# A change to a kernel

A Trainium2 kernel in raw Bass. Each change is traced through the code before it is run; then its result is given, and at the end why.

## The inputs

From the reference program:

~~~python
kernel_name = 'mk_adj_preln_d2_adj_r2_8cb5dd'
_drawn_inputs = setup_inputs
def setup_inputs(seed: int=0):
    np.random.seed(seed)
    _w = jnp.asarray
    def _rec_inputs():
        import jax
        import jax.numpy as jnp
        _gk = jax.random.key(seed)
        x = -9.806e-05 + 1 * jax.random.normal(jax.random.fold_in(_gk, 1), (4096, 64), jnp.float32)
        _a = jax.random.bernoulli(jax.random.fold_in(_gk, 2), 0.00390625, (4096, 4096))
        _a = jnp.logical_or(_a, jnp.swapaxes(_a, -1, -2))
        _a = jnp.logical_or(_a, jnp.eye(4096, dtype=bool))
        adj = _a.astype(jnp.int32)
        return (x, adj)
    x, adj = _rec_inputs()
    def _L0_gnn_setup():
        import jax, jax.numpy as jnp
        import numpy as np
        ALPHA = 0.2
        NEG_BIG = -9000000000000000.0
        key = jax.random.key(seed)
        k1, k2, k3, k4, k5 = jax.random.split(key, 5)
        N, M, F_in, F_out = (4096, 4096, 64, 64)
        item_embs = jax.random.normal(k1, (N, F_in), dtype=jnp.float32)
        entity_embs = jax.random.normal(k2, (M, F_in), dtype=jnp.float32)
        adj = jax.random.randint(k3, (N, M), 0, 2, dtype=jnp.int32)
        W = jax.random.normal(k4, (F_in, F_out), dtype=jnp.float32)
        a = jax.random.normal(k5, (2 * F_out, 1), dtype=jnp.float32)
        return {'item_embs': item_embs, 'entity_embs': entity_embs, 'adj': adj, 'W': W, 'a': a}
    _L0_gnn_all = _L0_gnn_setup()
    _L0_gnn_in = {k: v for k, v in _L0_gnn_all.items() if k in ('entity_embs', 'W', 'a')}
    del _L0_gnn_all
    def _L1_gnn_setup():
        import jax, jax.numpy as jnp
        import numpy as np
        N = 8192
        D = 64
        key = jax.random.key(seed)
        k1, k2, k3 = jax.random.split(key, 3)
        x = jax.random.normal(k1, (N, D), dtype=jnp.float32)
        adj_mat = jax.random.randint(k2, (N, N), 0, 2, dtype=jnp.int32)
        U = jax.random.normal(k3, (D, D), dtype=jnp.float32)
        return {'x': x, 'adj_mat': adj_mat, 'U': U}
    _L1_gnn_all = _L1_gnn_setup()
    _L1_gnn_in = {k: v for k, v in _L1_gnn_all.items() if k in ('U',)}
    del _L1_gnn_all
    return {'x': x, 'adj': adj, 'L0_gnn_entity_embs': _L0_gnn_in['entity_embs'], 'L0_gnn_W': _L0_gnn_in['W'], 'L0_gnn_a': _L0_gnn_in['a'], 'L1_gnn_U': _L1_gnn_in['U']}
def setup_inputs(seed=0):
    import zlib
    import numpy as np
    out = dict(_drawn_inputs(seed))
    spreads = {}
    factors = {}
    for name, (base, spread) in spreads.items():
        noise = np.random.default_rng([zlib.crc32(name.encode()), seed]).standard_normal(out[name].shape)
        drawn = base * np.exp(spread * noise) if base else spread * noise
        out[name] = jnp.asarray(drawn.astype(out[name].dtype))
    for name, factor in factors.items():
        out[name] = (out[name] * factor).astype(out[name].dtype)
    return out
~~~

## The kernel

This version passes the check below.

~~~python
from contextlib import ExitStack
import concourse.bass as bass
from concourse import mybir
def graph_layers_kernel(nc: bass.Bass, x, adj, V, W, a, U, out):
    fp32, fp16, bf16 = mybir.dt.float32, mybir.dt.float16, mybir.dt.bfloat16
    ALU = mybir.AluOpType
    ACT = mybir.ActivationFunctionType
    AX = mybir.AxisListType
    P = 128
    N, D = x.shape
    M = V.shape[0]
    NB = N // P
    NC = M // P
    G = 4
    NG = NC // G
    E = D + 1
    CB = 512 // E
    NSUM = -(-NB // CB)
    CLOSE, GATHER = 3, 4
    UNROLL = 6
    LOOPS = (NB - GATHER) // UNROLL
    AHEAD = 2
    BODY = NB - AHEAD - LOOPS * UNROLL
    SLOPE = 0.2
    MASKED = -float(2 ** 53)
    EPS = 1e-5
    H2SCALE = 4096.0
    QUARTER = M // 4
    ADJ_SLOTS, W_SLOTS, PT_SLOTS, T_BANKS = 6, 3, 4, 2
    EXP_AT, ELU_AT = (0, 2, 4, 6), 3
    PARTS = 4
    PB = NB // PARTS
    LN1_AT = (None, 3, 4, 5)
    LN1_OPS, LN1_VAR = 10, 6
    adj_blocks = adj.rearrange("(k p) m -> p k m", p=P)
    x_view = x.rearrange("(k p) d -> p k d", p=P)
    v_view = V.rearrange("(c p) d -> p c d", p=P)
    out_view = out.rearrange("(k p) d -> p k d", p=P)
    ctx = ExitStack()
    with ctx:
        def sb(name, shape, dt=fp32):
            return ctx.enter_context(nc.sbuf_tensor(name, shape, dt))
        def sem(name):
            return ctx.enter_context(nc.semaphore(name))
        adj_ring = [sb(f"adj{i}", [P, M], bf16) for i in range(ADJ_SLOTS)]
        w = [sb(f"w{i}", [P, M]) for i in range(W_SLOTS)]
        mask = sb("mask", [P, M], bf16)
        t_row = sb("t_row", [P, M])
        t_low = sb("t_low", [P, M])
        pt = sb("pt", [P, PT_SLOTS, G * P])
        ident = sb("ident", [P, P])
        x_sb = sb("x_sb", [P, NB, D])
        h1 = sb("h1", [P, NB, D])
        x1 = sb("x1", [P, NB, D])
        ve = sb("ve", [P, NC, E])
        vt = w[1][0:D, :].rearrange("p (g c) -> p g c", g=NG)
        work = x1
        w_sb = sb("w_sb", [D, D])
        u_sb = sb("u_sb", [P, P])
        a_sb = sb("a_sb", [D, 2])
        a_rep = sb("a_rep", [D, 2, P])
        wt = sb("wt", [D, D])
        ut = sb("ut", [P, P])
        wa1_row = sb("wa1_row", [P, D])
        wa2_rep = sb("wa2_rep", [D, P])
        s_high = sb("s_high", [P, NB])
        mean1 = sb("mean1", [P, NB])
        var1 = sb("var1", [P, NB])
        rstd1 = sb("rstd1", [P, NB])
        tmp1 = sb("tmp1", [P, NB])
        w_max = sb("w_max", [P, 1])
        neg_max = sb("neg_max", [P, 2])
        rden = sb("rden", [P, 1])
        hp = sb("hp", [P, D])
        x1_now = sb("x1_now", [P, D])
        hp_low = sb("hp_low", [P, D])
        hp_exp = sb("hp_exp", [P, D])
        hp_pos = sb("hp_pos", [P, D])
        elu = sb("elu", [P, D])
        stats = sb("stats", [P, 6])
        mv = sb("mv", [P, 2])
        var_eps = sb("var_eps", [P, 1])
        rstd2 = sb("rstd2", [P, 2])
        minus_half = sb("minus_half", [P, PB])
        h2s = sb("h2s", [P, D])
        h2c = sb("h2c", [P, D])
        h2hi = sb("h2hi", [P, 2, E], fp16)
        h2lo = sb("h2lo", [P, 2, D], fp16)
        rdeg = sb("rdeg", [P, NB])
        agg = w[2][:, 0:NB * D].rearrange("p (k d) -> p k d", d=D)
        aggt = w[0][:, 0:NB // 2 * P].rearrange("p (g c) -> p g c", g=PARTS)
        fin = h1
        sums = [ctx.enter_context(nc.psum_tensor(f"sums{i}", [P, 512], fp32)) for i in range(NSUM)]
        tb = [ctx.enter_context(nc.psum_tensor(f"tb{i}", [P, 512], fp32)) for i in range(T_BANKS)]
        att = ctx.enter_context(nc.psum_tensor("att", [P, 512], fp32))
        end_banks = [tb[0], tb[1], att, tb[0]]
        v_banks = [*sums, att, *tb]
        adj_in = [sem(f"adj_in{i}") for i in range(ADJ_SLOTS)]
        wa_in, u_in, out_stored = sem("wa_in"), sem("u_in"), sem("out_stored")
        v_in = [sem(f"v_in{i}") for i in range(PARTS)]
        x_in = [sem(f"x_in{i}") for i in range(PARTS)]
        u_zero = sem("u_zero")
        consts = sem("consts")
        a_repeated = sem("a_repeated")
        w_turned = sem("w_turned")
        w_copied = sem("w_copied")
        wa_made = sem("wa_made")
        wa_copied = sem("wa_copied")
        v_turned = sem("v_turned")
        v_copied = sem("v_copied")
        t_made = sem("t_made")
        t_copied = sem("t_copied")
        t_low_done = sem("t_low_done")
        ln1 = sem("ln1")
        rstd1_done = sem("rstd1_done")
        mask_done = sem("mask_done")
        leaky_done = sem("leaky_done")
        w_done = sem("w_done")
        max_neg = sem("max_neg")
        exp_w = sem("exp_w")
        transposed = sem("transposed")
        weights = sem("weights")
        attended = sem("attended")
        rden_done = sem("rden_done")
        hp_done = sem("hp_done")
        low_done = sem("low_done")
        pos_done = sem("pos_done")
        exp_done = sem("exp_done")
        sum_done = sem("sum_done")
        elu_done = sem("elu_done")
        x1_done = sem("x1_done")
        x1_kept = sem("x1_kept")
        stats_done = sem("stats_done")
        mv_done = sem("mv_done")
        eps_done = sem("eps_done")
        pow_done = sem("pow_done")
        rstd_done = sem("rstd_done")
        norm_done = sem("norm_done")
        relu_done = sem("relu_done")
        hi_done = sem("hi_done")
        lo_done = sem("lo_done")
        gathered = sem("gathered")
        rdeg_done = sem("rdeg_done")
        agg_done = sem("agg_done")
        agg_turned = sem("agg_turned")
        aggt_copied = sem("aggt_copied")
        product_done = sem("product_done")
        fin_done = sem("fin_done")
        block = ctx.enter_context(nc.Block())
        def run_steps(engine, step):
            for k in range(BODY):
                step(k, k, 0)
            with engine.Fori(0, LOOPS) as it:
                for u in range(UNROLL):
                    step(it * UNROLL + (BODY + u), BODY + u, it)
            for k in range(BODY + LOOPS * UNROLL, NB + GATHER):
                step(k, k, 0)
        def wait_all(engine, ready, *pairs):
            for _, value in pairs:
                if not isinstance(value, int):
                    engine.compute_val(value)
            engine.wait_ge(*ready)
            for semaphore, value in pairs:
                engine.wait_ge(semaphore, value)
        def live(s, lag):
            return lag <= s < NB + lag
        def at(tensor, q):
            return tensor[:, bass.ds(q, 1), :].rearrange("p o d -> p (o d)")
        @block.sync
        def _(sp):
            sp.dma_start(w_sb[:, :], W[:, :]).then_inc(wa_in, 16)
            with nc.allow_non_contiguous_dma(reason="2 x 64 numbers"):
                sp.dma_start(a_sb[:, :], a.rearrange("(h d) o -> d (h o)", h=2)).then_inc(wa_in, 16)
            for i in range(PARTS):
                chunks = slice(i * NC // PARTS, (i + 1) * NC // PARTS)
                sp.dma_start(ve[:, chunks, 0:D], v_view[:, chunks, :]).then_inc(v_in[i], 16)
                if i == 0:
                    sp.wait_ge(u_zero, 1)
                    for h in range(2):
                        sp.dma_start(u_sb[h * D:(h + 1) * D, h * D:(h + 1) * D], U[:, :]).then_inc(u_in, 16)
            for i in range(PARTS):
                rows = slice(i * PB, (i + 1) * PB)
                sp.wait_ge(fin_done, i + 1)
                sp.dma_start(out_view[:, rows, :], fin[:, rows, :]).then_inc(out_stored, 16)
            sp.wait_ge(out_stored, 16 * PARTS)
        @block.gpsimd
        def _(pool):
            def load(k, s):
                if s >= ADJ_SLOTS:
                    pool.wait_ge(gathered, k - (ADJ_SLOTS - 1))
                pool.dma_start(adj_ring[s % ADJ_SLOTS][:, :],
                               adj_blocks[:, bass.ds(k, 1), :].rearrange("p o m -> p (o m)"))\
                    .then_inc(adj_in[s % ADJ_SLOTS], 16)
            nc.gpsimd.memset(ident[:, :], 0.0).then_inc(consts, 1)
            pool.wait_ge(consts, 1)
            nc.gpsimd.affine_select(out=ident[:, :], in_=ident[:, :], compare_op=ALU.not_equal, fill=1.0,
                                    base=0, pattern=[[-1, P]], channel_multiplier=1).then_inc(consts, 1)
            for k in range(AHEAD):
                load(k, k)
            nc.gpsimd.memset(ve[:, :, D:E], 1.0).then_inc(consts, 1)
            nc.gpsimd.memset(h2hi[:, :, D:E], H2SCALE).then_inc(consts, 1)
            nc.gpsimd.memset(minus_half[:, :], -0.5).then_inc(consts, 1)
            pool.wait_ge(consts, 5)
            def wait(*pairs):
                wait_all(pool, (consts, 5), *pairs)
            def rstd1_part(i):
                part = slice(i * PB, (i + 1) * PB)
                pool.wait_ge(consts, 5)
                pool.wait_ge(ln1, i * LN1_OPS + LN1_VAR)
                nc.gpsimd.tensor_tensor(rstd1[:, part], var1[:, part], minus_half[:, :], ALU.pow).then_inc(rstd1_done, 1)
            rstd1_part(0)
            def residual(q, s):
                wait((hp_done, q + 1), *[(exp_done, q)] * (s >= 1))
                nc.gpsimd.tensor_scalar(hp_low[:, :], hp[:, :], 0.0, None, ALU.min).then_inc(low_done, 1)
                wait(*[(x1_done, q)] * (s >= 1))
                nc.gpsimd.tensor_scalar(hp_pos[:, :], hp[:, :], 0.0, None, ALU.max).then_inc(pos_done, 1)
                wait((exp_done, q + 1), (pos_done, q + 1))
                nc.gpsimd.tensor_tensor(elu[:, :], hp_exp[:, :], hp_pos[:, :], ALU.add).then_inc(sum_done, 1)
                wait((sum_done, q + 1))
                nc.gpsimd.tensor_scalar(hp_pos[:, :], elu[:, :], -1.0, None, ALU.add).then_inc(elu_done, 1)
                wait((elu_done, q + 1), *[(x1_kept, q), (norm_done, q)] * (s >= 1))
                nc.gpsimd.tensor_tensor(x1_now[:, :], hp_pos[:, :], at(x_sb, q), ALU.add).then_inc(x1_done, 1)
                wait((x1_done, q + 1))
                nc.gpsimd.tensor_copy(at(x1, q), x1_now[:, :]).then_inc(x1_kept, 1)
            def normalise(q, s):
                wait((mv_done, q + 1))
                nc.gpsimd.tensor_scalar(var_eps[:, :], mv[:, 1:2], EPS, None, ALU.add).then_inc(eps_done, 1)
                wait((eps_done, q + 1))
                nc.gpsimd.tensor_tensor(rstd2[:, 0:1], var_eps[:, :], minus_half[:, 0:1], ALU.pow).then_inc(pow_done, 1)
                wait((pow_done, q + 1))
                nc.gpsimd.tensor_scalar(rstd2[:, 1:2], rstd2[:, 0:1], H2SCALE, None, ALU.mult).then_inc(rstd_done, 1)
                wait((rstd_done, q + 1), *[(relu_done, q)] * (s >= 1))
                nc.gpsimd.tensor_scalar(h2c[:, :], x1_now[:, :], mv[:, 0:1], rstd2[:, 1:2],
                                        ALU.subtract, ALU.mult).then_inc(norm_done, 1)
                wait((norm_done, q + 1), *[(hi_done, q), (lo_done, q)] * (s >= 1))
                nc.gpsimd.tensor_scalar(h2s[:, :], h2c[:, :], 0.0, None, ALU.max).then_inc(relu_done, 1)
                wait((relu_done, q + 1), *[(gathered, q - 1)] * (s >= 2))
                nc.gpsimd.tensor_copy(h2hi[:, s % 2, 0:D], h2s[:, :]).then_inc(hi_done, 1)
                wait((hi_done, q + 1))
                nc.gpsimd.tensor_tensor(h2lo[:, s % 2, :], h2s[:, :], h2hi[:, s % 2, 0:D], ALU.subtract)\
                    .then_inc(lo_done, 1)
            def step(k, s, turn):
                if live(s, CLOSE):
                    residual(k - CLOSE, s - CLOSE)
                    normalise(k - CLOSE, s - CLOSE)
                if s in LN1_AT:
                    rstd1_part(LN1_AT.index(s))
                if s + AHEAD < NB:
                    load(k + AHEAD, s + AHEAD)
            run_steps(pool, step)
        @block.scalar
        def _(act):
            for i in range(PARTS):
                rows = slice(i * PB, (i + 1) * PB)
                act.dma_start(x_sb[:, rows, :], x_view[:, rows, :]).then_inc(x_in[i], 16)
            act.wait_ge(wa_in, 32)
            for h in range(2):
                nc.scalar.activation(a_rep[:, h, :], a_sb[:, h:h + 1].to_broadcast([D, P]), ACT.Copy)\
                    .then_inc(a_repeated, 1)
            act.wait_ge(w_turned, 1)
            nc.scalar.activation(wt[:, :], tb[0][0:D, 0:D], ACT.Copy).then_inc(w_copied, 1)
            act.wait_ge(wa_made, 1)
            nc.scalar.activation(wa1_row[:, :], tb[1][:, 0:D], ACT.Copy).then_inc(wa_copied, 1)
            nc.scalar.activation(wa2_rep[:, :], tb[1][0:D, P:2 * P], ACT.Copy).then_inc(wa_copied, 1)
            nc.scalar.activation(ut[:, :], tb[1][:, 2 * P:3 * P], ACT.Copy).then_inc(wa_copied, 1)
            for g in range(NG):
                act.wait_ge(v_turned, g + 1)
                nc.scalar.activation(vt[:, g, :], v_banks[g][0:D, :], ACT.Copy).then_inc(v_copied, 1)
            for g in range(NG):
                act.wait_ge(t_made, g + 1)
                nc.scalar.activation(t_row[:, g * 512:(g + 1) * 512], v_banks[g][:, :], ACT.Copy).then_inc(t_copied, 1)
            def exponentials(q, s, part):
                quarter = w[s % W_SLOTS][:, part * QUARTER:(part + 1) * QUARTER]
                act.wait_ge(w_done, q + 1)
                act.wait_ge(max_neg, q + 1)
                nc.scalar.activation(quarter, quarter, ACT.Exp, bias=neg_max[:, s % 2:s % 2 + 1]).then_inc(exp_w, 1)
            def evacuate(q, s, g):
                act.wait_ge(transposed, q * NG + (g + 1))
                if s * NG + g >= PT_SLOTS:
                    act.wait_ge(attended, q * NG + (g + 1 - PT_SLOTS))
                nc.scalar.activation(pt[:, g % PT_SLOTS, :], tb[g % T_BANKS][:, :], ACT.Copy).then_inc(weights, 1)
            def elu_exp(q, s):
                act.wait_ge(low_done, q + 1)
                if s >= 1:
                    act.wait_ge(sum_done, q)
                nc.scalar.activation(hp_exp[:, :], hp_low[:, :], ACT.Exp).then_inc(exp_done, 1)
            def step(k, s, turn):
                for g in range(NG):
                    if live(s, 1) and g in EXP_AT:
                        exponentials(k - 1, s - 1, EXP_AT.index(g))
                    if live(s, CLOSE) and g == ELU_AT:
                        elu_exp(k - CLOSE, s - CLOSE)
                    if live(s, 2):
                        evacuate(k - 2, s - 2, g)
            run_steps(act, step)
            for g in range(PARTS):
                act.wait_ge(agg_turned, g + 1)
                nc.scalar.activation(aggt[:, g, :], end_banks[g][:, :], ACT.Copy).then_inc(aggt_copied, 1)
        @block.vector
        def _(dve):
            n = [0]
            def chain(instruction):
                n[0] += 1
                instruction.then_inc(ln1, 1)
                dve.wait_ge(ln1, n[0])
            def normalise_part(i):
                part = slice(i * PB, (i + 1) * PB)
                xp, hh, ww = x_sb[:, part, :], h1[:, part, :], work[:, part, :]
                mean, var, tmp, rstd = mean1[:, part], var1[:, part], tmp1[:, part], rstd1[:, part]
                def wide(col):
                    return col.unsqueeze(2).to_broadcast([P, PB, D])
                dve.wait_ge(x_in[i], 16)
                chain(nc.vector.tensor_reduce(mean, xp, AX.X, ALU.add))
                chain(nc.vector.tensor_scalar(mean, mean, 1.0 / D, None, ALU.mult))
                chain(nc.vector.tensor_tensor(hh, xp, wide(mean), ALU.subtract))
                chain(nc.vector.tensor_tensor(ww, hh, hh, ALU.mult))
                chain(nc.vector.tensor_reduce(tmp, ww, AX.X, ALU.add))
                chain(nc.vector.tensor_scalar(var, tmp, 1.0 / D, EPS, ALU.mult, ALU.add))
                assert n[0] == i * LN1_OPS + LN1_VAR
                dve.wait_ge(rstd1_done, i + 1)
                chain(nc.vector.scalar_tensor_tensor(out=hh, in0=hh, scalar=0.0, in1=wide(rstd), op0=ALU.max, op1=ALU.mult))
                dve.wait_ge(wa_copied, 3)
                chain(nc.vector.tensor_tensor(ww, hh, wa1_row[:, :].unsqueeze(1).to_broadcast([P, PB, D]), ALU.mult))
                chain(nc.vector.tensor_reduce(tmp, ww, AX.X, ALU.add))
                chain(nc.vector.tensor_scalar(s_high[:, part], tmp, 1.0 - SLOPE, None, ALU.mult))
            nc.vector.memset(u_sb[:, :], 0.0).then_inc(u_zero, 1)
            normalise_part(0)
            for g in range(NG):
                dve.wait_ge(t_copied, g + 1)
                part = slice(g * 512, (g + 1) * 512)
                nc.vector.tensor_scalar(t_low[:, part], t_row[:, part], SLOPE, None, ALU.mult).then_inc(t_low_done, 1)
            def make_mask(k, s, turn):
                dve.wait_ge(adj_in[s % ADJ_SLOTS], turn * 16 + 16 * (s // ADJ_SLOTS + 1))
                if s >= 1:
                    dve.wait_ge(w_done, k)
                nc.vector.tensor_scalar(mask[:, :], adj_ring[s % ADJ_SLOTS][:, :], 0.0, MASKED, ALU.is_le, ALU.mult)\
                    .then_inc(mask_done, 1)
            def leaky(k, s):
                dve.wait_ge(t_low_done, NG)
                if s >= W_SLOTS:
                    dve.wait_ge(transposed, (k - (W_SLOTS - 1)) * NG)
                nc.vector.scalar_tensor_tensor(out=w[s % W_SLOTS][:, :], in0=t_row[:, :],
                                               scalar=s_high[:, bass.ds(k, 1)], in1=t_low[:, :],
                                               op0=ALU.add, op1=ALU.max).then_inc(leaky_done, 1)
            def add_mask(k, s):
                wait_all(dve, (t_copied, NG), (mask_done, k + 1), (leaky_done, k + 1), *[(max_neg, k)] * (s >= 1))
                nc.vector.tensor_tensor_reduce(
                    out=w[s % W_SLOTS][:, :], in0=mask[:, :], in1=w[s % W_SLOTS][:, :], scale=1.0,
                    scalar=-3.0e38, op0=ALU.add, op1=ALU.max, accum_out=w_max[:, :]).then_inc(w_done, 1)
            def negate(k, s):
                dve.wait_ge(w_done, k + 1)
                if s >= 2:
                    dve.wait_ge(exp_w, 4 * (k - 1))
                nc.vector.tensor_scalar(neg_max[:, s % 2:s % 2 + 1], w_max[:, :], -1.0, None, ALU.mult)\
                    .then_inc(max_neg, 1)
            def divide(q, s):
                dve.wait_ge(attended, q * NG + NG)
                nc.vector.reciprocal(rden[:, :], att[:, D:E]).then_inc(rden_done, 1)
                dve.wait_ge(rden_done, q + 1)
                if s >= 1:
                    dve.wait_ge(pos_done, q)
                nc.vector.scalar_tensor_tensor(out=hp[:, :], in0=att[:, 0:D], scalar=rden[:, 0:1], in1=at(h1, q),
                                               op0=ALU.mult, op1=ALU.add).then_inc(hp_done, 1)
            def statistics(q, s):
                dve.wait_ge(x1_done, q + 1)
                nc.vector.bn_stats(stats[:, :], x1_now[:, :]).then_inc(stats_done, 1)
                dve.wait_ge(x_in[0], 16)
                dve.wait_ge(stats_done, q + 1)
                if s >= 1:
                    dve.wait_ge(norm_done, q)
                nc.vector.bn_aggr(mv[:, :], stats[:, :]).then_inc(mv_done, 1)
            def step(k, s, turn):
                if live(s, CLOSE):
                    divide(k - CLOSE, s - CLOSE)
                if live(s, 0):
                    make_mask(k, s, turn)
                    leaky(k, s)
                if live(s, CLOSE):
                    statistics(k - CLOSE, s - CLOSE)
                if live(s, 0):
                    add_mask(k, s)
                    negate(k, s)
                if s in LN1_AT:
                    normalise_part(LN1_AT.index(s))
            run_steps(dve, step)
            dve.wait_ge(gathered, NB)
            for b in range(NSUM):
                c0, m = b * CB, min(CB, NB - b * CB)
                bank = sums[b][:, 0:m * E].rearrange("p (c e) -> p c e", e=E)
                nc.vector.reciprocal(rdeg[:, c0:c0 + m], bank[:, :, D:E].rearrange("p c o -> p (c o)"))\
                    .then_inc(rdeg_done, 1)
                dve.wait_ge(rdeg_done, b + 1)
                nc.vector.tensor_tensor(agg[:, c0:c0 + m, :], bank[:, :, 0:D],
                                        rdeg[:, c0:c0 + m].unsqueeze(2).to_broadcast([P, m, D]), ALU.mult)\
                    .then_inc(agg_done, 1)
            dve.wait_ge(x1_kept, NB)
            for g in range(PARTS):
                rows = slice(g * PB, (g + 1) * PB)
                dve.wait_ge(product_done, g + 1)
                nc.vector.scalar_tensor_tensor(out=fin[:, rows, :], in0=sums[g][:, :].rearrange("p (c d) -> p c d", d=D),
                                               scalar=0.0, in1=x1[:, rows, :], op0=ALU.max, op1=ALU.add)\
                    .then_inc(fin_done, 1)
        @block.tensor
        def _(pe):
            def turn_over(out_ap, in_ap, rows=P):
                return nc.tensor.transpose(out_ap, in_ap, ident[0:rows, 0:rows])
            pe.wait_ge(consts, 2)
            pe.wait_ge(wa_in, 32)
            turn_over(tb[0][0:D, 0:D], w_sb[:, :], D).then_inc(w_turned, 1)
            for g in range(NG):
                if g % (NG // PARTS) == 0:
                    pe.wait_ge(v_in[g // (NG // PARTS)], 16)
                if v_banks[g] is tb[0]:
                    pe.wait_ge(w_copied, 1)
                if v_banks[g] is tb[1]:
                    pe.wait_ge(wa_copied, 3)
                for i in range(G):
                    last = turn_over(v_banks[g][0:D, i * P:(i + 1) * P], ve[:, g * G + i, 0:D])
                last.then_inc(v_turned, 1)
                if g == 0:
                    pe.wait_ge(a_repeated, 2)
                    pe.wait_ge(w_copied, 1)
                    pe.wait_ge(u_in, 32)
                    nc.tensor.matmul(tb[1][:, 0:D], a_rep[:, 0, :], wt[:, :], start=True, stop=True)
                    nc.tensor.matmul(tb[1][0:D, P:2 * P], wt[:, :], a_rep[:, 1, :], start=True, stop=True)
                    turn_over(tb[1][:, 2 * P:3 * P], u_sb[:, :]).then_inc(wa_made, 1)
            pe.wait_ge(wa_copied, 3)
            for g in range(NG):
                pe.wait_ge(v_copied, g + 1)
                nc.tensor.matmul(v_banks[g][:, :], wa2_rep[:, :], vt[:, g, :], start=True, stop=True).then_inc(t_made, 1)
            pe.wait_ge(consts, 5)
            pe.wait_ge(t_copied, NG)
            def transposes(q, s, g):
                pe.wait_ge(exp_w, 4 * q + (g // 2 + 1))
                if s > 0 or g >= T_BANKS:
                    pe.wait_ge(weights, q * NG + (g + 1 - T_BANKS))
                for i in range(G):
                    c = g * G + i
                    last = turn_over(tb[g % T_BANKS][:, i * P:(i + 1) * P], w[s % W_SLOTS][:, c * P:(c + 1) * P])
                last.then_inc(transposed, 1)
            def attend(q, s, g):
                pe.wait_ge(weights, q * NG + (g + 1))
                if g == 0 and s >= 1:
                    pe.wait_ge(hp_done, q)
                for i in range(G):
                    c = g * G + i
                    last = nc.tensor.matmul(att[:, 0:E], pt[:, g % PT_SLOTS, i * P:(i + 1) * P], ve[:, c, :],
                                            start=(c == 0), stop=(c == NC - 1))
                last.then_inc(attended, 1)
            def gather(q, s, chunks):
                if chunks[0] == 0:
                    pe.wait_ge(lo_done, q + 1)
                    pe.wait_ge(hi_done, q + 1)
                for c in chunks:
                    columns = adj_ring[s % ADJ_SLOTS][:, c * P:(c + 1) * P]
                    bank, at0 = sums[c // CB], (c % CB) * E
                    nc.tensor.matmul(bank[:, at0:at0 + E], columns, h2hi[:, s % 2, :],
                                     start=(s == 0 and c % CB == 0), stop=False, skip_group_check=True)
                    last = nc.tensor.matmul(bank[:, at0:at0 + D], columns, h2lo[:, s % 2, :],
                                            start=False, stop=(s == NB - 1), skip_group_check=True)
                if chunks[-1] == NC - 1:
                    last.then_inc(gathered, 1)
            def step(k, s, turn):
                for g in range(NG):
                    if live(s, 2):
                        transposes(k - 2, s - 2, g)
                        if g >= 1:
                            attend(k - 2, s - 2, g - 1)
                    if live(s, GATHER):
                        gather(k - GATHER, s - GATHER, range(g * G, g * G + G))
                if live(s, 2):
                    attend(k - 2, s - 2, NG - 1)
            run_steps(pe, step)
            def product(g):
                pe.wait_ge(aggt_copied, g + 1)
                for i in range(G):
                    pair = slice(i * P, (i + 1) * P)
                    last = nc.tensor.matmul(sums[g][:, pair], aggt[:, g, pair], ut[:, :], start=True, stop=True)
                last.then_inc(product_done, 1)
            for g in range(PARTS):
                pe.wait_ge(agg_done, ((g + 1) * PB - 1) // CB + 1)
                if g == PARTS - 1:
                    product(0)
                for i in range(G):
                    b = g * PB + 2 * i
                    last = turn_over(end_banks[g][:, i * P:(i + 1) * P], agg[:, b:b + 2, :].rearrange("p b d -> p (b d)"))
                last.then_inc(agg_turned, 1)
            for g in range(1, PARTS):
                product(g)
_INS = ['x', 'adj', 'L0_gnn_entity_embs', 'L0_gnn_W', 'L0_gnn_a', 'L1_gnn_U']
_OUTS = [((4096, 64), 'float32')]
def kernel(**inputs):
    import numpy as _np
    import concourse.bacc as _bacc
    from concourse import mybir as _mybir
    from concourse.bass_utils import run_bass_kernel_spmd as _run
    nc = _bacc.Bacc("TRN2", target_bir_lowering=False, num_devices=1)
    arrays, args = {}, []
    for name in _INS:
        a = _np.ascontiguousarray(inputs[name])
        arrays[f"in_{name}_dram"] = a
        args.append(nc.dram_tensor(f"in_{name}_dram", a.shape, _mybir.dt.from_np(a.dtype), kind="ExternalInput").ap())
    for i, (shape, dtype) in enumerate(_OUTS):
        dt = _mybir.dt.from_np(_np.dtype(dtype))
        args.append(nc.dram_tensor(f"out_{i}_dram", shape, dt, kind="ExternalOutput").ap())
    graph_layers_kernel(nc, *args)
    r = _run(nc, [arrays], core_ids=[0])
    return r.results[0]["out_0_dram"]
~~~

## The check

Each version is built for the chip and then run in the instruction-level simulator with its race detector on. The run must end, and the outputs must be finite and agree with the reference within bounds. A version can fail by a data race, a semaphore race, a deadlock, NaN or inf, wrong values, a read of memory that it has not written, or a refusal by the build. The simulator fills memory that was never written with NaN and refuses most reads of bytes that still belong to an earlier tile. The race detector takes semaphore waits and drains, with what follows from them, as order. Queue order serves between TensorE's matmuls and transposes, except in the row-tile case below; on another engine it does not order a compute instruction's write after an earlier compute instruction's read, whatever the distance. It also counts as data races, when nothing orders them, two engines on one PSUM bank and 32-partition quadrant, reads included; two matmuls from different row tiles of one tiling mode into one bank and quadrant; and two Pool instructions in which different Q7 cores both read or both write the same 16 partitions, the cores being counted from each operand's start partition. A wait on an engine's compute instruction covers its earlier compute instructions. Most reads of SBUF or PSUM bytes last written under another tensor's name are refused, padding included.

## Change 1, to the kernel above

~~~diff
--- before.py
+++ after.py
@@ -22,16 +22,23 @@
     AHEAD = 2
     BODY = NB - AHEAD - LOOPS * UNROLL
     SLOPE = 0.2
-    MASKED = -float(2 ** 53)
+    MASKED = float(2 ** 53)
     EPS = 1e-5
     H2SCALE = 4096.0
     QUARTER = M // 4
     ADJ_SLOTS, W_SLOTS, PT_SLOTS, T_BANKS = 6, 3, 4, 2
-    EXP_AT, ELU_AT = (0, 2, 4, 6), 3
+    EXP_AT, ELU_AT, RELU_AT = (1, 2, 4, 6), 3, 7
+    HALVES = 2
+    SPLIT = (0, 1)
+    HG = NG // HALVES
+    NS = len(SPLIT)
+    WSCALE_LN = 7.624618986159398
     PARTS = 4
     PB = NB // PARTS
     LN1_AT = (None, 3, 4, 5)
     LN1_OPS, LN1_VAR = 10, 6
+    GATHER_AT = ((), (0, 1), (2,), (3,), (4,), (5,), (6,), (7,))
+    CONSTS = 7
     adj_blocks = adj.rearrange("(k p) m -> p k m", p=P)
     x_view = x.rearrange("(k p) d -> p k d", p=P)
     v_view = V.rearrange("(c p) d -> p c d", p=P)
@@ -48,11 +55,17 @@
         t_row = sb("t_row", [P, M])
         t_low = sb("t_low", [P, M])
         pt = sb("pt", [P, PT_SLOTS, G * P])
+        pt_hi = sb("pt_hi", [P, NS, G * P], fp16)
+        pt_lo = sb("pt_lo", [P, NS, G * P], fp16)
         ident = sb("ident", [P, P])
         x_sb = sb("x_sb", [P, NB, D])
         h1 = sb("h1", [P, NB, D])
         x1 = sb("x1", [P, NB, D])
         ve = sb("ve", [P, NC, E])
+        v16 = sb("v16", [P, HALVES, NS * G, E + 2 * D], bf16)
+        v_split = ve[:, :, 0:D].rearrange("p (h c) d -> p h c d", h=HALVES)[:, :, 0:NS * G, :]
+        v_rest = w[2][:, 0:HALVES * NS * G * D].rearrange("p (h c d) -> p h c d", h=HALVES, d=D)
+        v16_parts = [slice(0, D), slice(E, E + D), slice(E + D, E + 2 * D)]
         vt = w[1][0:D, :].rearrange("p (g c) -> p g c", g=NG)
         work = x1
         w_sb = sb("w_sb", [D, D])
@@ -68,8 +81,10 @@
         var1 = sb("var1", [P, NB])
         rstd1 = sb("rstd1", [P, NB])
         tmp1 = sb("tmp1", [P, NB])
-        w_max = sb("w_max", [P, 1])
-        neg_max = sb("neg_max", [P, 2])
+        w_min = sb("w_min", [P, 2])
+        bias = sb("bias", [P, 2])
+        wscale_ln = sb("wscale_ln", [P, 1])
+        att_sb = sb("att_sb", [P, 2, E])
         rden = sb("rden", [P, 1])
         hp = sb("hp", [P, D])
         x1_now = sb("x1_now", [P, D])
@@ -80,7 +95,7 @@
         stats = sb("stats", [P, 6])
         mv = sb("mv", [P, 2])
         var_eps = sb("var_eps", [P, 1])
-        rstd2 = sb("rstd2", [P, 2])
+        rstd2 = sb("rstd2", [P, 1])
         minus_half = sb("minus_half", [P, PB])
         h2s = sb("h2s", [P, D])
         h2c = sb("h2c", [P, D])
@@ -116,24 +131,26 @@
         mask_done = sem("mask_done")
         leaky_done = sem("leaky_done")
         w_done = sem("w_done")
-        max_neg = sem("max_neg")
+        bias_done = sem("bias_done")
         exp_w = sem("exp_w")
         transposed = sem("transposed")
         weights = sem("weights")
+        weights_hi = sem("weights_hi")
+        weights_lo = sem("weights_lo")
+        v16_made = sem("v16_made")
+        att_copied = sem("att_copied")
         attended = sem("attended")
         rden_done = sem("rden_done")
         hp_done = sem("hp_done")
         low_done = sem("low_done")
         pos_done = sem("pos_done")
         exp_done = sem("exp_done")
-        sum_done = sem("sum_done")
         elu_done = sem("elu_done")
         x1_done = sem("x1_done")
         x1_kept = sem("x1_kept")
         stats_done = sem("stats_done")
         mv_done = sem("mv_done")
         eps_done = sem("eps_done")
-        pow_done = sem("pow_done")
         rstd_done = sem("rstd_done")
         norm_done = sem("norm_done")
         relu_done = sem("relu_done")
@@ -200,49 +217,72 @@
             nc.gpsimd.memset(ve[:, :, D:E], 1.0).then_inc(consts, 1)
             nc.gpsimd.memset(h2hi[:, :, D:E], H2SCALE).then_inc(consts, 1)
             nc.gpsimd.memset(minus_half[:, :], -0.5).then_inc(consts, 1)
-            pool.wait_ge(consts, 5)
+            nc.gpsimd.memset(wscale_ln[:, :], WSCALE_LN).then_inc(consts, 1)
+            nc.gpsimd.memset(v16[:, :, :, D:E], 1.0).then_inc(consts, 1)
+            pool.wait_ge(consts, CONSTS)
             def wait(*pairs):
-                wait_all(pool, (consts, 5), *pairs)
+                wait_all(pool, (consts, CONSTS), *pairs)
             def rstd1_part(i):
                 part = slice(i * PB, (i + 1) * PB)
-                pool.wait_ge(consts, 5)
+                pool.wait_ge(consts, CONSTS)
                 pool.wait_ge(ln1, i * LN1_OPS + LN1_VAR)
                 nc.gpsimd.tensor_tensor(rstd1[:, part], var1[:, part], minus_half[:, :], ALU.pow).then_inc(rstd1_done, 1)
             rstd1_part(0)
-            def residual(q, s):
+            for i in range(PARTS):
+                pool.wait_ge(v_in[i], 16)
+            nc.gpsimd.tensor_copy(v16[:, :, :, v16_parts[0]], v_split).then_inc(v16_made, 1)
+            pool.wait_ge(v16_made, 1)
+            nc.gpsimd.tensor_tensor(v_rest, v_split, v16[:, :, :, v16_parts[0]], ALU.subtract).then_inc(v16_made, 1)
+            pool.wait_ge(v16_made, 2)
+            nc.gpsimd.tensor_copy(v16[:, :, :, v16_parts[1]], v_rest).then_inc(v16_made, 1)
+            pool.wait_ge(v16_made, 3)
+            nc.gpsimd.tensor_tensor(v16[:, :, :, v16_parts[2]], v_rest, v16[:, :, :, v16_parts[1]], ALU.subtract)\
+                .then_inc(v16_made, 1)
+            def split_rest(q, s, i):
+                g = i // NS * HG + i % NS
+                wait((weights, q * NG + (g + 1)), (weights_hi, q * (HALVES * NS) + (i + 1)))
+                nc.gpsimd.tensor_tensor(pt_lo[:, g % HG, :], pt[:, g % PT_SLOTS, :], pt_hi[:, g % HG, :],
+                                        ALU.subtract).then_inc(weights_lo, 1)
+            def elu_sides(q, s):
                 wait((hp_done, q + 1), *[(exp_done, q)] * (s >= 1))
                 nc.gpsimd.tensor_scalar(hp_low[:, :], hp[:, :], 0.0, None, ALU.min).then_inc(low_done, 1)
-                wait(*[(x1_done, q)] * (s >= 1))
-                nc.gpsimd.tensor_scalar(hp_pos[:, :], hp[:, :], 0.0, None, ALU.max).then_inc(pos_done, 1)
-                wait((exp_done, q + 1), (pos_done, q + 1))
-                nc.gpsimd.tensor_tensor(elu[:, :], hp_exp[:, :], hp_pos[:, :], ALU.add).then_inc(sum_done, 1)
-                wait((sum_done, q + 1))
-                nc.gpsimd.tensor_scalar(hp_pos[:, :], elu[:, :], -1.0, None, ALU.add).then_inc(elu_done, 1)
+                wait(*[(elu_done, q)] * (s >= 1))
+                nc.gpsimd.tensor_scalar(hp_pos[:, :], hp[:, :], 0.0, -1.0, ALU.max, ALU.add).then_inc(pos_done, 1)
+            def residual(q, s):
+                wait((exp_done, q + 1), (pos_done, q + 1), *[(x1_done, q)] * (s >= 1))
+                nc.gpsimd.tensor_tensor(elu[:, :], hp_exp[:, :], hp_pos[:, :], ALU.add).then_inc(elu_done, 1)
                 wait((elu_done, q + 1), *[(x1_kept, q), (norm_done, q)] * (s >= 1))
-                nc.gpsimd.tensor_tensor(x1_now[:, :], hp_pos[:, :], at(x_sb, q), ALU.add).then_inc(x1_done, 1)
+                nc.gpsimd.tensor_tensor(x1_now[:, :], elu[:, :], at(x_sb, q), ALU.add).then_inc(x1_done, 1)
                 wait((x1_done, q + 1))
                 nc.gpsimd.tensor_copy(at(x1, q), x1_now[:, :]).then_inc(x1_kept, 1)
-            def normalise(q, s):
+            def spread(q, s):
                 wait((mv_done, q + 1))
-                nc.gpsimd.tensor_scalar(var_eps[:, :], mv[:, 1:2], EPS, None, ALU.add).then_inc(eps_done, 1)
-                wait((eps_done, q + 1))
-                nc.gpsimd.tensor_tensor(rstd2[:, 0:1], var_eps[:, :], minus_half[:, 0:1], ALU.pow).then_inc(pow_done, 1)
-                wait((pow_done, q + 1))
-                nc.gpsimd.tensor_scalar(rstd2[:, 1:2], rstd2[:, 0:1], H2SCALE, None, ALU.mult).then_inc(rstd_done, 1)
-                wait((rstd_done, q + 1), *[(relu_done, q)] * (s >= 1))
-                nc.gpsimd.tensor_scalar(h2c[:, :], x1_now[:, :], mv[:, 0:1], rstd2[:, 1:2],
-                                        ALU.subtract, ALU.mult).then_inc(norm_done, 1)
-                wait((norm_done, q + 1), *[(hi_done, q), (lo_done, q)] * (s >= 1))
-                nc.gpsimd.tensor_scalar(h2s[:, :], h2c[:, :], 0.0, None, ALU.max).then_inc(relu_done, 1)
-                wait((relu_done, q + 1), *[(gathered, q - 1)] * (s >= 2))
-                nc.gpsimd.tensor_copy(h2hi[:, s % 2, 0:D], h2s[:, :]).then_inc(hi_done, 1)
+                nc.gpsimd.tensor_scalar(var_eps[:, :], mv[:, 1:2], EPS, H2SCALE ** -2, ALU.add, ALU.mult).then_inc(eps_done, 1)
+                wait((eps_done, q + 1), *[(relu_done, q)] * (s >= 1))
+                nc.gpsimd.tensor_tensor(rstd2[:, :], var_eps[:, :], minus_half[:, 0:1], ALU.pow).then_inc(rstd_done, 1)
+                nc.gpsimd.tensor_scalar(h2c[:, :], x1_now[:, :], mv[:, 0:1], None, ALU.subtract).then_inc(norm_done, 1)
+            def h2_rest(q, s):
                 wait((hi_done, q + 1))
                 nc.gpsimd.tensor_tensor(h2lo[:, s % 2, :], h2s[:, :], h2hi[:, s % 2, 0:D], ALU.subtract)\
                     .then_inc(lo_done, 1)
             def step(k, s, turn):
-                if live(s, CLOSE):
-                    residual(k - CLOSE, s - CLOSE)
-                    normalise(k - CLOSE, s - CLOSE)
+                q, sq = k - CLOSE, s - CLOSE
+                if live(s, 2):
+                    split_rest(k - 2, s - 2, 0)
+                if live(s, CLOSE):
+                    elu_sides(q, sq)
+                if live(s, 2):
+                    split_rest(k - 2, s - 2, 1)
+                if live(s, CLOSE):
+                    residual(q, sq)
+                if live(s, 2):
+                    split_rest(k - 2, s - 2, 2)
+                if live(s, CLOSE):
+                    spread(q, sq)
+                if live(s, 2):
+                    split_rest(k - 2, s - 2, 3)
+                if live(s, CLOSE):
+                    h2_rest(q, sq)
                 if s in LN1_AT:
                     rstd1_part(LN1_AT.index(s))
                 if s + AHEAD < NB:
@@ -268,28 +308,57 @@
                 nc.scalar.activation(vt[:, g, :], v_banks[g][0:D, :], ACT.Copy).then_inc(v_copied, 1)
             for g in range(NG):
                 act.wait_ge(t_made, g + 1)
-                nc.scalar.activation(t_row[:, g * 512:(g + 1) * 512], v_banks[g][:, :], ACT.Copy).then_inc(t_copied, 1)
+                nc.scalar.activation(t_row[:, g * 512:(g + 1) * 512], v_banks[g][:, :], ACT.Copy, scale=-1.0)\
+                    .then_inc(t_copied, 1)
             def exponentials(q, s, part):
+                if part == 0:
+                    act.wait_ge(consts, CONSTS)
+                    act.wait_ge(w_done, q + 1)
+                    if s >= 2:
+                        act.wait_ge(exp_w, 4 * (q - 1))
+                    nc.scalar.activation(bias[:, s % 2:s % 2 + 1], w_min[:, s % 2:s % 2 + 1], ACT.Identity,
+                                         bias=wscale_ln[:, 0:1]).then_inc(bias_done, 1)
                 quarter = w[s % W_SLOTS][:, part * QUARTER:(part + 1) * QUARTER]
                 act.wait_ge(w_done, q + 1)
-                act.wait_ge(max_neg, q + 1)
-                nc.scalar.activation(quarter, quarter, ACT.Exp, bias=neg_max[:, s % 2:s % 2 + 1]).then_inc(exp_w, 1)
+                act.wait_ge(bias_done, q + 1)
+                nc.scalar.activation(quarter, quarter, ACT.Exp, bias=bias[:, s % 2:s % 2 + 1], scale=-1.0).then_inc(exp_w, 1)
             def evacuate(q, s, g):
                 act.wait_ge(transposed, q * NG + (g + 1))
-                if s * NG + g >= PT_SLOTS:
-                    act.wait_ge(attended, q * NG + (g + 1 - PT_SLOTS))
+                if s >= 1 or g >= HG:
+                    act.wait_ge(attended, q * NG + (g + 1 - HG))
+                if g % HG in SPLIT:
+                    nc.scalar.activation(pt_hi[:, g % HG, :], tb[g % T_BANKS][:, :], ACT.Copy).then_inc(weights_hi, 1)
                 nc.scalar.activation(pt[:, g % PT_SLOTS, :], tb[g % T_BANKS][:, :], ACT.Copy).then_inc(weights, 1)
+            def copy_att(q, s):
+                act.wait_ge(attended, q * NG + NG)
+                if s >= 2:
+                    act.wait_ge(hp_done, q - 1)
+                nc.scalar.activation(att_sb[:, s % 2, :], att[:, 0:E], ACT.Copy).then_inc(att_copied, 1)
             def elu_exp(q, s):
                 act.wait_ge(low_done, q + 1)
                 if s >= 1:
-                    act.wait_ge(sum_done, q)
+                    act.wait_ge(elu_done, q)
                 nc.scalar.activation(hp_exp[:, :], hp_low[:, :], ACT.Exp).then_inc(exp_done, 1)
+            def h2_high(q, s):
+                act.wait_ge(rstd_done, q + 1)
+                act.wait_ge(norm_done, q + 1)
+                if s >= 1:
+                    act.wait_ge(lo_done, q)
+                nc.scalar.activation(h2s[:, :], h2c[:, :], ACT.Relu, scale=rstd2[:, 0:1]).then_inc(relu_done, 1)
+                act.wait_ge(relu_done, q + 1)
+                if s >= 2:
+                    act.wait_ge(gathered, q - 1)
+                nc.scalar.activation(h2hi[:, s % 2, 0:D], h2s[:, :], ACT.Copy).then_inc(hi_done, 1)
             def step(k, s, turn):
+                if live(s, CLOSE):
+                    copy_att(k - CLOSE, s - CLOSE)
                 for g in range(NG):
                     if live(s, 1) and g in EXP_AT:
                         exponentials(k - 1, s - 1, EXP_AT.index(g))
                     if live(s, CLOSE) and g == ELU_AT:
                         elu_exp(k - CLOSE, s - CLOSE)
+                    if live(s, CLOSE) and g == RELU_AT:
+                        h2_high(k - CLOSE, s - CLOSE)
                     if live(s, 2):
                         evacuate(k - 2, s - 2, g)
             run_steps(act, step)
@@ -322,7 +391,7 @@
                 dve.wait_ge(wa_copied, 3)
                 chain(nc.vector.tensor_tensor(ww, hh, wa1_row[:, :].unsqueeze(1).to_broadcast([P, PB, D]), ALU.mult))
                 chain(nc.vector.tensor_reduce(tmp, ww, AX.X, ALU.add))
-                chain(nc.vector.tensor_scalar(s_high[:, part], tmp, 1.0 - SLOPE, None, ALU.mult))
+                chain(nc.vector.tensor_scalar(s_high[:, part], tmp, SLOPE - 1.0, None, ALU.mult))
             nc.vector.memset(u_sb[:, :], 0.0).then_inc(u_zero, 1)
             normalise_part(0)
             for g in range(NG):
@@ -337,30 +406,27 @@
                     .then_inc(mask_done, 1)
             def leaky(k, s):
                 dve.wait_ge(t_low_done, NG)
+                if s == 2:
+                    dve.wait_ge(v16_made, 4)
                 if s >= W_SLOTS:
                     dve.wait_ge(transposed, (k - (W_SLOTS - 1)) * NG)
                 nc.vector.scalar_tensor_tensor(out=w[s % W_SLOTS][:, :], in0=t_row[:, :],
                                                scalar=s_high[:, bass.ds(k, 1)], in1=t_low[:, :],
-                                               op0=ALU.add, op1=ALU.max).then_inc(leaky_done, 1)
+                                               op0=ALU.add, op1=ALU.min).then_inc(leaky_done, 1)
             def add_mask(k, s):
-                wait_all(dve, (t_copied, NG), (mask_done, k + 1), (leaky_done, k + 1), *[(max_neg, k)] * (s >= 1))
+                wait_all(dve, (t_copied, NG), (mask_done, k + 1), (leaky_done, k + 1), *[(bias_done, k - 1)] * (s >= 2))
                 nc.vector.tensor_tensor_reduce(
                     out=w[s % W_SLOTS][:, :], in0=mask[:, :], in1=w[s % W_SLOTS][:, :], scale=1.0,
-                    scalar=-3.0e38, op0=ALU.add, op1=ALU.max, accum_out=w_max[:, :]).then_inc(w_done, 1)
-            def negate(k, s):
-                dve.wait_ge(w_done, k + 1)
-                if s >= 2:
-                    dve.wait_ge(exp_w, 4 * (k - 1))
-                nc.vector.tensor_scalar(neg_max[:, s % 2:s % 2 + 1], w_max[:, :], -1.0, None, ALU.mult)\
-                    .then_inc(max_neg, 1)
+                    scalar=3.0e38, op0=ALU.add, op1=ALU.min, accum_out=w_min[:, s % 2:s % 2 + 1]).then_inc(w_done, 1)
+            def invert(q, s):
+                dve.wait_ge(att_copied, q + 1)
+                nc.vector.reciprocal(rden[:, :], att_sb[:, s % 2, D:E]).then_inc(rden_done, 1)
             def divide(q, s):
-                dve.wait_ge(attended, q * NG + NG)
-                nc.vector.reciprocal(rden[:, :], att[:, D:E]).then_inc(rden_done, 1)
                 dve.wait_ge(rden_done, q + 1)
                 if s >= 1:
                     dve.wait_ge(pos_done, q)
-                nc.vector.scalar_tensor_tensor(out=hp[:, :], in0=att[:, 0:D], scalar=rden[:, 0:1], in1=at(h1, q),
-                                               op0=ALU.mult, op1=ALU.add).then_inc(hp_done, 1)
+                nc.vector.scalar_tensor_tensor(out=hp[:, :], in0=att_sb[:, s % 2, 0:D], scalar=rden[:, 0:1],
+                                               in1=at(h1, q), op0=ALU.mult, op1=ALU.add).then_inc(hp_done, 1)
             def statistics(q, s):
                 dve.wait_ge(x1_done, q + 1)
                 nc.vector.bn_stats(stats[:, :], x1_now[:, :]).then_inc(stats_done, 1)
@@ -371,15 +437,17 @@
                 nc.vector.bn_aggr(mv[:, :], stats[:, :]).then_inc(mv_done, 1)
             def step(k, s, turn):
                 if live(s, CLOSE):
+                    invert(k - CLOSE, s - CLOSE)
+                if live(s, 0):
+                    make_mask(k, s, turn)
+                if live(s, CLOSE):
                     divide(k - CLOSE, s - CLOSE)
                 if live(s, 0):
-                    make_mask(k, s, turn)
                     leaky(k, s)
                 if live(s, CLOSE):
                     statistics(k - CLOSE, s - CLOSE)
                 if live(s, 0):
                     add_mask(k, s)
-                    negate(k, s)
                 if s in LN1_AT:
                     normalise_part(LN1_AT.index(s))
             run_steps(dve, step)
@@ -428,7 +496,8 @@
             for g in range(NG):
                 pe.wait_ge(v_copied, g + 1)
                 nc.tensor.matmul(v_banks[g][:, :], wa2_rep[:, :], vt[:, g, :], start=True, stop=True).then_inc(t_made, 1)
-            pe.wait_ge(consts, 5)
+            pe.wait_ge(consts, CONSTS)
+            pe.wait_ge(v16_made, 4)
             pe.wait_ge(t_copied, NG)
             def transposes(q, s, g):
                 pe.wait_ge(exp_w, 4 * q + (g // 2 + 1))
@@ -439,11 +508,25 @@
                     last = turn_over(tb[g % T_BANKS][:, i * P:(i + 1) * P], w[s % W_SLOTS][:, c * P:(c + 1) * P])
                 last.then_inc(transposed, 1)
             def attend(q, s, g):
-                pe.wait_ge(weights, q * NG + (g + 1))
+                if g % HG in SPLIT:
+                    pe.wait_ge(weights_lo, q * (HALVES * NS) + (g // HG * NS + g % HG + 1))
+                    pe.wait_ge(weights_hi, q * (HALVES * NS) + (g // HG * NS + g % HG + 1))
+                else:
+                    pe.wait_ge(weights, q * NG + (g + 1))
                 if g == 0 and s >= 1:
-                    pe.wait_ge(hp_done, q)
+                    pe.wait_ge(att_copied, q)
                 for i in range(G):
                     c = g * G + i
+                    if g % HG in SPLIT:
+                        high, low = (part[:, g % HG, i * P:(i + 1) * P] for part in (pt_hi, pt_lo))
+                        v0, v1, v2 = (v16[:, c // (HG * G), c % (HG * G), part]
+                                      for part in (slice(0, E), *v16_parts[1:]))
+                        nc.tensor.matmul(att[:, 0:E], high, v0, start=(c == 0), stop=False)
+                        nc.tensor.matmul(att[:, 0:D], high, v1, start=False, stop=False)
+                        nc.tensor.matmul(att[:, 0:D], high, v2, start=False, stop=False)
+                        nc.tensor.matmul(att[:, 0:E], low, v0, start=False, stop=False)
+                        last = nc.tensor.matmul(att[:, 0:D], low, v1, start=False, stop=False)
+                        continue
                     last = nc.tensor.matmul(att[:, 0:E], pt[:, g % PT_SLOTS, i * P:(i + 1) * P], ve[:, c, :],
                                             start=(c == 0), stop=(c == NC - 1))
                 last.then_inc(attended, 1)
@@ -463,12 +546,14 @@
             def step(k, s, turn):
                 for g in range(NG):
                     if live(s, 2):
+                        if g >= 2:
+                            attend(k - 2, s - 2, g - 2)
                         transposes(k - 2, s - 2, g)
-                        if g >= 1:
-                            attend(k - 2, s - 2, g - 1)
                     if live(s, GATHER):
-                        gather(k - GATHER, s - GATHER, range(g * G, g * G + G))
+                        for chunks in GATHER_AT[g]:
+                            gather(k - GATHER, s - GATHER, range(chunks * G, chunks * G + G))
                 if live(s, 2):
+                    attend(k - 2, s - 2, NG - 2)
                     attend(k - 2, s - 2, NG - 1)
             run_steps(pe, step)
             def product(g):
~~~

### Trace

1. The diff, hunk by hunk.
 - Constants: `MASKED` turns positive; `EXP_AT` is (1,2,4,6); `RELU_AT`, `HALVES=2`, `SPLIT=(0,1)`, `HG=4`, `NS=2`, `WSCALE_LN`, `GATHER_AT`, `CONSTS=7` are new.
 - Buffers: `pt_hi`, `pt_lo`, `v16`, `w_min`, `bias`, `wscale_ln`, `att_sb`; `v_rest` lies in `w[2]`; `rstd2` has one column.
 - Semaphores: `bias_done`, `weights_hi`, `weights_lo`, `v16_made`, `att_copied` in; `max_neg`, `sum_done`, `pow_done` out.
 - Pool: two memsets, four instructions for `v16`, `split_rest`, and the residual and norm rearranged.
 - ACT: negated `t_row`, bias, second copy of `tb`, `copy_att`, `h2_high`.
 - DVE: signs and min, `negate` removed, `invert` split off, `add_mask` waits changed.
 - PE: split attend, lag of two groups, gather schedule.

2. Sizes. NB=NC=32, NG=8, LOOPS=4, BODY=6, so the loop covers k=6..29 with s=6..11; slots modulo 2, 3 and 6 repeat. The additions are 2048+2048+6176+520 and a few bytes, about 10.8 KB. The old tensors: adj 49152, w 49152, mask 8192, t 32768, pt 8192, x/h1/x1 24576, ve 8320, the rest about 7.3 KB, about 187.6 KB. The new total is about 198.4 KB, against about 208 KiB usable. It fits by more than 14 KB.

3. Signs. `t_row` = -t, `t_low` = -0.2t, `s_high` = -0.8s. `op0=ALU.add, op1=ALU.min` gives -max(t+0.8s, 0.2t), the negative of the old value. Masked entries gain 2^53, `w_min` is the row minimum, and the diagonal keeps one entry unmasked. Exp takes `scale=-1.0` with bias w_min + ln 2048: the largest weight is 2048, masked ones are 0. fp16 holds 2048. Does the scale disturb the division? Numerator and column D carry the same factor, in split and plain groups alike. It cancels.

4. v16. `v_split` is [P,2,8,64] of `ve` with 16 chunks per half. In `attend`, `c // 16, c % 16` with g%4 in {0,1} gives c%16 in 0..7, inside the 8. Slices: v0 0:64, ones at 64, v1 65:129, v2 129:193, filling width 193. Three free dimensions fit the three-pair operand layout. The ones are memset before `consts` 7; each Pool step waits on the previous `v16_made`. The DMA writes are met by `pool.wait_ge(v_in[i], 16)`. `v_rest` uses `w[2]`; does leaky overwrite it early? `if s == 2: dve.wait_ge(v16_made, 4)` closes it.
 Precision: fp16 high+low has about 22 bits, three bf16 parts about 24, and only low times v2 is dropped. The result stays near fp32.

5. Split slots. Take q=0, g=4. ACT waits attended ≥ 1, then writes `pt_hi[0]` and `pt[0]`. Does Pool still read old `pt[0]`? attend(0) waited `weights_lo` 1, the Pool reader of that slot, so attended 1 covers it. Pool's write to `pt_lo[0]` waits weights ≥ 5, whose ACT producer waited attended 1. At q=1, g=0: attended ≥ 8+1-4=5, that is attend(4) of q=0. Counts: split_rest i=0..3 maps to g=0,1,4,5; PE waits g//4*2+g%4+1 = 1,2,3,4. They match.
 `tb` is read twice by ACT; `weights` follows the second read and PE waits on it, so the bank is free before the next transpose.

6. att. The first matmul is c=0 with v0 over 0:E and start, so all 65 columns are set; later 0:D matmuls accumulate within them. The last is c=31, g=7, plain, stop=True. Pairing fp16 with bf16 is what `gather` also does, with both operands of 16 bits. Are different widths inside one group refused by a group check? The first start covers the wider extent and no second start falls in the bank before stop; no printed line shows a refusal, and the Trainium skill's PSUM page makes overwrite or add depend on bits that one start clears. A small risk is left.
 Bank conflict: ACT's `copy_att` waits attended 8(q+1), and PE's next start waits `att_copied` q. DVE no longer reads `att`.
 `att_sb` slot reuse waits `hp_done` q-1, the divide of q-2. Closed.

7. `rden` is rewritten by `invert`, and the old wait through PE on `hp_done` is gone. Is divide(q-1)'s read ordered before it? statistics(q-1) on DVE waits x1_done q, which follows elu_done, pos_done and hp_done q on Pool. That wait precedes `invert` of the next step, also in the tail steps 32 to 34. Closed.

8. `w_min` and `bias`. add_mask(k) waits `bias_done` k-1, the reader of block k-2 in that slot. The bias write waits exp_w 4(q-1), all four Exps of q-2. The removed `negate` wait on w_done is not lost: make_mask(k+1) waits `w_done` k+1.

9. Pool and ACT chain. `hp_pos` waits elu_done q; `elu` waits x1_done q; `hp_exp` waits elu_done q; `x1_now` waits x1_kept and norm_done q. bn_stats's read of `x1_now` is before mv_done, on which Pool waited before norm. `var_eps` is rewritten after mv_done q+1, which followed norm_done q, and a wait on norm covers the earlier pow read. `rstd2` and `h2c` are written after relu_done q. `h2s` waits lo_done q, itself behind hi_done. `h2hi` waits gathered q-1, and `h2lo` inherits this through hi_done. The value (var+eps)·2^-24 to the power -0.5 is 4096·rstd, right for the Relu scale.

10. Deadlock, step k. ACT begins with copy_att(k-3), fed by PE at the end of step k-1. DVE inverts, masks k (loaded at Pool step k-2), divides. Pool does split 0 (needs evac 0), low, split 1 (evac 1), then needs exp_done from ACT at g=3. ACT reaches g=3 after evac 2: transposes(2) needs attend(0), fed by split 0. evac 4 needs attended 1; evac 5 needs attend(1) at PE g=3, fed by split 1. transposes(6) needs attend(4), hence split 2, which follows residual, fed by exp at g=3. transposes(7) needs attend(5), hence split 3, which follows `spread`; that needs DVE statistics, fed by x1_done and by leaky(k), whose transposes belong to block k-3.
 ACT g=7 h2_high needs norm_done and gathered k-4, produced in PE step k-1. Pool h2_rest then proceeds, and load(k+2) waits gathered k-3, PE's step k gather of block k-4, fed by lo_done of step k-1. PE's attends 6 and 7 wait for evacs around h2_high; none of its inputs lies later on PE. No cycle appears. At s=3..5 `rstd1_part` waits for DVE's same step, whose adj block is loaded already.

11. Gather. `GATHER_AT` covers chunks 0..7 once, in order; the lo/hi waits happen at chunk 0 and `gathered` fires at c=31. The end uses `att` and `tb` after agg_done; DVE's invert(31) waited att_copied 32, which follows the last evacuation. Closed.

12. Weighing. No fault was found. The riskiest new access is the `rden` rewrite in `invert`, closed by `dve.wait_ge(x1_done, q + 1)` in `statistics`; next is reuse of `pt_lo` and `pt`, closed by the `attended` wait in `evacuate`. What remains is a possible refusal of the mixed-width group. The forecast is a pass.

Verdict before the run: it passes the check (chance of passing: 87 in 100).

### Result

The version passed the check.

## Why change 1 passed

A near version failed with a data race:

~~~text
RaceCondition: Single-core race (core 0)
WRITE(w2) without proper synchronization with prior op READ(w2) which is Pool instruction #19, but this WRITE is only synchronized with Pool instructions through #18.
Prior Instruction I-98 :  PL TensorTensor wait:S[v16_made]>=3 out=[dt.bfloat16@v16_set+129:[[3088, 128], [193, 16], [1, 64]]] in=[dt.float32@w2_set:[[4096, 128], [1, 1024]], dt.bfloat16@v16_set+65:[[3088, 128], [193, 16], [1, 64]]] op=AluOpType.subtract  update:S[v16_made]++1
[cut]
~~~

From that version to this one:

~~~diff
--- before.py
+++ after.py
@@ -407,4 +407,6 @@
             def leaky(k, s):
                 dve.wait_ge(t_low_done, NG)
+                if s == 2:
+                    dve.wait_ge(v16_made, 4)
                 if s >= W_SLOTS:
                     dve.wait_ge(transposed, (k - (W_SLOTS - 1)) * NG)
~~~

The easiest place to break is the scratch `v_rest`, which lies in `w[2]` and so shares bytes with the score ring. Pool reads it last in the fourth `v16` instruction, the subtract that fills `v16_parts[2]`. DVE first writes `w[2]` in `leaky` at s = 2. The guard `if s >= W_SLOTS` starts at 3, and no other wait in `leaky` or before it covers that subtract. `dve.wait_ge(v16_made, 4)` at s == 2 does, since the fourth increment comes from the subtract itself.

The near version lacks only that wait. Its message names the subtract (I-98, waiting on `S[v16_made]>=3`, reading `w2_set`) as Pool instruction #19 and a WRITE(w2) synchronized only through #18. The writer's line is cut from the message. It is likely the `leaky` write at s = 2. The rule, that a write must be ordered after another engine's earlier read, is the check's and the message's.

Later writes of `w[2]` (s = 5 on) wait on `transposed`, and PE waited `v16_made` 4 before its first block transpose. The kernel before the change had no Pool scratch in `w[2]`, so it needed no such wait.

On a chip. No chip run of this version is shown, and a pass in the simulator leaves that open.

The trace in hindsight. The forecast was right. Step 4 decided it: it asked whether `leaky` overwrites `v_rest` early and closed this with the very wait that the near version lacks. Step 12 ranked the `rden` rewrite as riskiest, and that order also holds in the code. The space sum (about 198.4 KB against about 208 KiB), the `weights_lo` counts 1 to 4, the `attended` values 1 and 5, and the `gathered` values recount correctly. The pass settles step 6's open doubt: the builder and simulator accept the accumulation group of mixed widths in `att`. It also bears out steps 4 and 10 in the simulator, on precision and on the absence of a cycle. No step rested on left-out lines.

To carry over. When setup scratch is laid over one slot of a ring, find the first ring write to that slot and check that it waits for the last setup read, because a reuse guard that begins at the slot count skips that first write.
